# Start-up of the first aggregation, spacing of the layer-0 norm pipeline, and placement of the mix transposes in the slot schedule

A Trainium2 kernel in raw Bass, reviewed for correctness before it was run.

## The reference

~~~python
import numpy as np
import jax
import jax.numpy as jnp
def _softmax(x, axis=-1):
    return jax.nn.softmax(x, axis=axis)
def _gelu(x):
    return jax.nn.gelu(x, approximate=True)
def _silu(x):
    return jax.nn.silu(x)
def _sigmoid(x):
    return jax.nn.sigmoid(x)
def _layernorm(x, axis=-1, eps=1e-05):
    m = jnp.mean(x, axis=axis, keepdims=True)
    v = jnp.var(x, axis=axis, keepdims=True)
    return (x - m) / jnp.sqrt(v + eps)
def _scatter_add(tgt, idx, src, axis=0):
    return tgt.at[idx].add(src)
def _segment_sum(src, seg, n):
    return jax.ops.segment_sum(src, seg, n)
kernel_name = 'mk_adj_resnorm_d4_adj_r2_2fde83'
def setup_inputs(seed: int=0):
    np.random.seed(seed)
    _w = jnp.asarray
    def _rec_inputs():
        import jax
        import jax.numpy as jnp
        _gk = jax.random.key(seed)
        x = 7.22e-05 + 1 * jax.random.normal(jax.random.fold_in(_gk, 1), (16, 512, 128), jnp.float32)
        _a = jax.random.bernoulli(jax.random.fold_in(_gk, 2), 0.00390625, (512, 512))
        _a = jnp.logical_or(_a, jnp.eye(512, dtype=bool))
        _af = _a.astype(jnp.float32)
        _af = _af * jax.random.uniform(jax.random.fold_in(_gk, 3), (512, 512), jnp.float32, 0.05, 1)
        adj = _af
        return (x, adj)
    x, adj = _rec_inputs()
    def _L0_gnn_setup():
        import jax, jax.numpy as jnp
        import numpy as np
        B, N, F_IN, F_OUT = (8, 4096, 128, 128)
        EPS = 1e-12
        key = jax.random.key(seed)
        k1, k2, k3, k4 = jax.random.split(key, 4)
        x = jax.random.normal(k1, (B, N, F_IN), dtype=jnp.float32)
        adj = jax.random.uniform(k2, (N, N), dtype=jnp.float32)
        weight = jax.random.normal(k3, (F_IN, F_OUT), dtype=jnp.float32) * 0.05
        bias = jax.random.normal(k4, (F_OUT,), dtype=jnp.float32) * 0.05
        return {'x': x, 'adj': adj, 'weight': weight, 'bias': bias}
    _L0_gnn_all = _L0_gnn_setup()
    _L0_gnn_in = {k: v for k, v in _L0_gnn_all.items() if k in ('weight', 'bias')}
    del _L0_gnn_all
    def _L1_gnn_setup():
        import jax, jax.numpy as jnp
        import numpy as np
        B, N, D = (32, 512, 128)
        TIME_STEP = 5
        key = jax.random.key(seed)
        ks = jax.random.split(key, 12)
        s2 = 1.0 / np.sqrt(2 * D)
        s1 = 1.0 / np.sqrt(D)
        return {'input': jax.random.normal(ks[0], (B, N, D), jnp.float32), 'in_matrix': jax.random.uniform(ks[1], (N, N), jnp.float32), 'out_matrix': jax.random.uniform(ks[2], (N, N), jnp.float32), 'w3_w': jax.random.normal(ks[3], (D, 2 * D), jnp.float32) * s2, 'w3_b': jnp.zeros((D,), jnp.float32), 'u3_w': jax.random.normal(ks[4], (D, D), jnp.float32) * s1, 'u3_b': jnp.zeros((D,), jnp.float32), 'w4_w': jax.random.normal(ks[5], (D, 2 * D), jnp.float32) * s2, 'w4_b': jnp.zeros((D,), jnp.float32), 'w5_w': jax.random.normal(ks[6], (D, 2 * D), jnp.float32) * s2, 'w5_b': jnp.zeros((D,), jnp.float32), 'u5_w': jax.random.normal(ks[7], (D, D), jnp.float32) * s1, 'u5_b': jnp.zeros((D,), jnp.float32), 'time_step': TIME_STEP}
    _L1_gnn_all = _L1_gnn_setup()
    _L1_gnn_in = {k: v for k, v in _L1_gnn_all.items() if k in ('w3_w', 'w3_b', 'u3_w', 'u3_b', 'w4_w', 'w4_b', 'w5_w', 'w5_b', 'u5_w', 'u5_b')}
    del _L1_gnn_all
    def _L2_gnn_setup():
        import jax, jax.numpy as jnp
        import numpy as np
        B, N, C_IN, C_OUT = (8, 1024, 128, 128)
        key = jax.random.key(seed)
        k1, k2, k3 = jax.random.split(key, 3)
        x = jax.random.normal(k1, (B, N, C_IN), dtype=jnp.float32)
        adj = jax.random.uniform(k2, (N, N), dtype=jnp.float32)
        W = jax.random.normal(k3, (C_OUT, C_IN), dtype=jnp.float32) * (1.0 / np.sqrt(C_IN))
        b = jnp.zeros((C_OUT,), dtype=jnp.float32)
        return {'x': x, 'adj': adj, 'W': W, 'b': b}
    _L2_gnn_all = _L2_gnn_setup()
    _L2_gnn_in = {k: v for k, v in _L2_gnn_all.items() if k in ('W', 'b')}
    del _L2_gnn_all
    def _L3_gnn_setup():
        import jax, jax.numpy as jnp
        import numpy as np
        NEG = -9000000000000000.0
        key = jax.random.key(seed)
        k1, k2, k3, k4 = jax.random.split(key, 4)
        B, N, F_in, F_out, MAX_E = (8192, 16, 128, 128, 128)
        inp = jax.random.normal(k1, (B, N, F_in), dtype=jnp.float32)
        adj = jax.random.uniform(k2, (N, N), dtype=jnp.float32)
        limit = 1.414 * np.sqrt(6.0 / (F_in + F_out))
        W = jax.random.uniform(k3, (2, F_in, F_out), dtype=jnp.float32, minval=-limit, maxval=limit)
        e = jnp.ones((1, MAX_E), dtype=jnp.float32)
        stdv = 1.0 / np.sqrt(F_out)
        bias = jax.random.uniform(k4, (F_out,), dtype=jnp.float32, minval=-stdv, maxval=stdv)
        return {'input': inp, 'adj': adj, 'W': W, 'e': e, 'bias': bias}
    _L3_gnn_all = _L3_gnn_setup()
    _L3_gnn_in = {k: v for k, v in _L3_gnn_all.items() if k in ('W', 'e', 'bias')}
    del _L3_gnn_all
    return {'x': x, 'adj': adj, 'L0_gnn_weight': _L0_gnn_in['weight'], 'L0_gnn_bias': _L0_gnn_in['bias'], 'L1_gnn_w3_w': _L1_gnn_in['w3_w'], 'L1_gnn_w3_b': _L1_gnn_in['w3_b'], 'L1_gnn_u3_w': _L1_gnn_in['u3_w'], 'L1_gnn_u3_b': _L1_gnn_in['u3_b'], 'L1_gnn_w4_w': _L1_gnn_in['w4_w'], 'L1_gnn_w4_b': _L1_gnn_in['w4_b'], 'L1_gnn_w5_w': _L1_gnn_in['w5_w'], 'L1_gnn_w5_b': _L1_gnn_in['w5_b'], 'L1_gnn_u5_w': _L1_gnn_in['u5_w'], 'L1_gnn_u5_b': _L1_gnn_in['u5_b'], 'L2_gnn_W': _L2_gnn_in['W'], 'L2_gnn_b': _L2_gnn_in['b'], 'L3_gnn_W': _L3_gnn_in['W'], 'L3_gnn_e': _L3_gnn_in['e'], 'L3_gnn_bias': _L3_gnn_in['bias']}
def reference(x, adj, L0_gnn_weight, L0_gnn_bias, L1_gnn_w3_w, L1_gnn_w3_b, L1_gnn_u3_w, L1_gnn_u3_b, L1_gnn_w4_w, L1_gnn_w4_b, L1_gnn_w5_w, L1_gnn_w5_b, L1_gnn_u5_w, L1_gnn_u5_b, L2_gnn_W, L2_gnn_b, L3_gnn_W, L3_gnn_e, L3_gnn_bias):
    import jax
    import jax.numpy as jnp
    def _L0_gnn_ref(x, adj, weight, bias):
        import jax, jax.numpy as jnp
        import numpy as np
        B, N, F_IN, F_OUT = (8, 4096, 128, 128)
        EPS = 1e-12
        y = jnp.einsum('nm,bmf->bnf', adj, x)
        y = y + x
        y = jnp.einsum('bnf,fo->bno', y, weight) + bias
        norm = jnp.sqrt(jnp.sum(y * y, axis=2, keepdims=True))
        y = y / jnp.maximum(norm, EPS)
        return y
    def _L1_gnn_ref(input, in_matrix, out_matrix, w3_w, w3_b, u3_w, u3_b, w4_w, w4_b, w5_w, w5_b, u5_w, u5_b, time_step):
        import jax, jax.numpy as jnp
        import numpy as np
        B, N, D = (32, 512, 128)
        TIME_STEP = 5
        def step(h, _):
            m_in = jnp.einsum('nm,bmd->bnd', in_matrix, h)
            m_out = jnp.einsum('nm,bmd->bnd', out_matrix, h)
            av = jnp.concatenate([m_in, m_out], axis=-1)
            u3 = h @ u3_w.T + u3_b
            z = jax.nn.sigmoid(av @ w3_w.T + w3_b + u3)
            r = jax.nn.sigmoid(av @ w4_w.T + w4_b + u3)
            hv = jnp.tanh(av @ w5_w.T + w5_b + (r * h @ u5_w.T + u5_b))
            h = (1.0 - z) * h + z * hv
            return (h, None)
        h, _ = jax.lax.scan(step, input, None, length=time_step)
        return h
    def _L2_gnn_ref(x, adj, W, b):
        import jax, jax.numpy as jnp
        import numpy as np
        B, N, C_IN, C_OUT = (8, 1024, 128, 128)
        n = x.shape[1]
        A_hat = adj + jnp.eye(n, dtype=adj.dtype)
        d = jnp.sum(A_hat, axis=-1) ** (-0.5)
        A_norm = d[:, None] * A_hat * d[None, :]
        out = jnp.einsum('nm,bmc->bnc', A_norm, x)
        out = jnp.einsum('bnc,oc->bno', out, W) + b
        return out
    def _L3_gnn_ref(input, adj, W, e, bias):
        import jax, jax.numpy as jnp
        import numpy as np
        NEG = -9000000000000000.0
        h0 = jnp.einsum('bnf,fg->bng', input, W[0])
        h1 = jnp.einsum('bnf,fg->bng', input, W[1])
        m = adj > 0
        idx = jnp.cumsum(m.reshape(-1).astype(jnp.int32)) - 1
        vals = e[0][idx].reshape(adj.shape)
        A = jnp.where(m, vals, jnp.float32(NEG))
        A = jax.nn.softmax(A, axis=1)
        M = jnp.eye(adj.shape[0], dtype=A.dtype)
        out = jnp.einsum('ij,bjg->big', A * M, h0) + jnp.einsum('ij,bjg->big', A * (1.0 - M), h1)
        return out + bias[None, None, :]
    x = _layernorm(x + _L0_gnn_ref(x, adj, L0_gnn_weight, L0_gnn_bias), axis=-1)
    x = _layernorm(x + _L1_gnn_ref(x, adj, adj, L1_gnn_w3_w, L1_gnn_w3_b, L1_gnn_u3_w, L1_gnn_u3_b, L1_gnn_w4_w, L1_gnn_w4_b, L1_gnn_w5_w, L1_gnn_w5_b, L1_gnn_u5_w, L1_gnn_u5_b, 5), axis=-1)
    x = _layernorm(x + _L2_gnn_ref(x, adj, L2_gnn_W, L2_gnn_b), axis=-1)
    x = _layernorm(x + _L3_gnn_ref(x, adj, L3_gnn_W, L3_gnn_e, L3_gnn_bias), axis=-1)
    return x
_drawn_inputs = setup_inputs
def setup_inputs(seed=0):
    import zlib
    import numpy as np
    out = dict(_drawn_inputs(seed))
    spreads = {'L1_gnn_w3_b': (0.0, 0.33),
     'L1_gnn_u3_b': (0.0, 0.295),
     'L1_gnn_w4_b': (0.0, 0.8),
     'L1_gnn_w5_b': (0.0, 0.1),
     'L1_gnn_u5_b': (0.0, 0.1),
     'L2_gnn_b': (0.0, 0.1),
     'L3_gnn_e': (1.0, 0.6)}
    factors = {'L0_gnn_bias': 7.12}
    for name, (base, spread) in spreads.items():
        noise = np.random.default_rng([zlib.crc32(name.encode()), seed]).standard_normal(out[name].shape)
        drawn = base * np.exp(spread * noise) if base else spread * noise
        out[name] = jnp.asarray(drawn.astype(out[name].dtype))
    for name, factor in factors.items():
        out[name] = (out[name] * factor).astype(out[name].dtype)
    return out
~~~

## The kernel before

This version passed the check below.

Parts that the change does not touch are left out, as marked.

~~~python
from contextlib import ExitStack
import concourse.bass as bass
from concourse import mybir
P = 128
B, N, D = 16, 512, 128
T = N // P
STEPS = 5
EPS_NORM, EPS_LN = 1e-12, 1e-5
NEG = -9000000000000000.0
LOWEST = -3.0e38
COUNT_CAP = 200.0
F32 = mybir.dt.float32
F32R = mybir.dt.float32r
BF16 = mybir.dt.bfloat16
I32 = mybir.dt.int32
ALU = mybir.AluOpType
ACT = mybir.ActivationFunctionType
L0, L2, L3 = 0, STEPS + 1, STEPS + 2
UNITS = B * (STEPS + 3)
LAST = B * STEPS
AFTER = B * (STEPS + 1)
LOOP_FROM = 3 * B
LOOPS = STEPS - 3
STATE_LAG = 4
LAGS = {"turn": (0, 0, 0, 0), "add": (2, 1, None, None), "stats": (2, 1, 1, 1), "norm": (4, 3, 2, 2), "split": (5, 4, 12, None),
        "cross": (5, None, 12, None), "back": (6, None, 13, None)}
RING = 8
IN_STEP = 10
SLOTS = UNITS + 1 + LAGS["norm"][3] + 1
def stage(u):
    return u // B
def is_step(u):
    return B <= u < AFTER
def is_inner(u):
    return B <= u < LAST
def turn_lag(u):
    if is_inner(u):
        return STATE_LAG
    if stage(u) == L0:
        return 2
    if not is_step(u):
        return 1
    k = u - LAST
    return STATE_LAG + k // 4 if k <= IN_STEP else k - 5
def lag(what, u):
    if what == "add" and B - 2 <= u < B:
        return 1
    return LAGS[what][0 if stage(u) == L0 else 1 if is_step(u) else stage(u) - L2 + 2]
NORMED = sorted((u for u in range(UNITS) if not is_inner(u)), key=lambda u: (u + turn_lag(u), -u))
ADDED = [*range(B - 3), B - 2, B - 3, B - 1]
SPLIT = sorted((u for u in NORMED if stage(u) != L3), key=lambda u: u + turn_lag(u) + lag("split", u))
def norms_at(s, what):
    return [u for u in NORMED if lag(what, u) is not None and u + turn_lag(u) + lag(what, u) == s]
def by_dve(n):
    return T // 2 if stage(n) == L0 or is_step(n) and n - LAST >= IN_STEP - 2 else 0
SHARED = [u for u in NORMED if by_dve(u)]
HALVES = (slice(0, T // 2), slice(T // 2, T))
ADJ_AT = 9
BEFORE_AT = 2
OWNER_AT = 4
WEIGHTS_AT = 13
CHOSEN_AT = [B + 8 + 3 * k for k in range(T)]
LATE_AT = [at + 2 for at in CHOSEN_AT]
VALUE_AT = [at + 2 for at in CHOSEN_AT]
SUM_AT = VALUE_AT[-1] + 2
WHOLE_AT = SUM_AT + 2
L2_AT = WHOLE_AT + T
assert L2_AT + T < LOOP_FROM
DIAG_AT = LAST
DIAG_EXP_AT = AFTER + 3
EXP_AT = AFTER + 5
INV_AT = EXP_AT + T
MIX_AT = EXP_AT + T
assert MIX_AT + T <= UNITS - B
def turns_at(s):
    found = []
    if is_inner(s - STATE_LAG):
        found.append(("state", s - STATE_LAG))
    if s == ADJ_AT:
        found.append(("adj", 0))
    if MIX_AT <= s < MIX_AT + T:
        found.append(("mix", s - MIX_AT))
    found += [("back", u) for u in norms_at(s, "cross")]
    if s == BEFORE_AT:
        found.append(("before", 0))
    if s == OWNER_AT:
        found.append(("owner", 0))
    if WEIGHTS_AT <= s < WEIGHTS_AT + 2:
# ... lines 89 to 93 left out
    found += [("result", u) for u in norms_at(s, "turn") if is_step(u)]
    return found
TURNS = [x for s in range(SLOTS) for x in turns_at(s)]
TURN_NO = {x: i for i, x in enumerate(TURNS)}
def read_by_act(turn):
    return turn[0] == "back" and stage(turn[1]) == L0
def reads(k):
    return sum(read_by_act(x) == read_by_act(TURNS[k]) for x in TURNS[:k + 1])
def nth(order, u):
# ... lines 103 to 105 left out
def graph_layers(nc, x, adj, w0, b0, w3, b3, u3, ub3, w4, b4, w5, b5, u5, ub5, w2, b2, wl3, e, bl3, mix_dram, d_dram, out):
    with ExitStack() as ctx:
        def sb(name, shape, dt=F32):
            return ctx.enter_context(nc.sbuf_tensor(name, shape, dt))
        def sem(name):
            return ctx.enter_context(nc.semaphore(name))
        def bank(name):
            return ctx.enter_context(nc.psum_tensor(name, [P, N], F32))
# ... lines 114 to 119 left out
        with nc.sbuf_tensor("mix", [P, T, N], F32) as mix:
            pass
        eye_hi = sb("eye_hi", [P, T, N], F32R)
        with nc.sbuf_tensor("chosen", [P, T, N], F32R) as chosen:
            pass
        with ExitStack() as again:
            _, d_cols = (again.enter_context(nc.sbuf_tensor(n, [P, w], F32)) for n, w in (("above_d_cols", (T - 1) * N), ("d_cols", N)))
        eye_lo = sb("eye_lo", [P, T, N], F32R)
        later = sb("later", [P, T, N])
        with nc.sbuf_tensor("rows", [P, T, N], F32) as rows:
            pass
        with nc.sbuf_tensor("share_rows", [P, 2, N], F32) as share_rows:
# ... lines 132 to 134 left out
        with nc.sbuf_tensor("agg_all", [P, 2, N], F32) as agg_all:
# ... lines 136 to 140 left out
        W_R, W_ZR, W_H, U_GATE, U_CAND = range(5)
# ... lines 142 to 144 left out
        with ExitStack() as again:
            _, owner_hi, owner_lo = (again.enter_context(nc.sbuf_tensor(n, [P, w * P], t))
# ... lines 147 to 154 left out
        B_R, B_Z, B_H = range(3)
# ... lines 156 to 167 left out
        SHARE_DIAG, SHARE_REST = range(2)
# ... lines 169 to 245 left out
            with eng.Fori(0, LOOPS * B, B) as done:
                for s in range(LOOP_FROM, LOOP_FROM + B):
                    slot(s, lambda v: v + done)
            for s in range(LOOP_FROM + LOOPS * B, SLOTS):
                slot(s, lambda v: v)
        block = ctx.enter_context(nc.Block())
        @block.sync
        def _(sp):
            def col(v):
                return v.rearrange("(d o) -> d o", o=1)
            def row(v):
                return v.rearrange("(o d) -> o d", o=1)
            def load_x(b):
                sp.dma_start(res[:, b, :, :], x[b].rearrange("(p t) d -> p t d", t=T)).then_inc(x_in[b], 16)
            for t in range(T):
                sp.dma_start(rows[:, t, :], adj.rearrange("(p t) m -> t p m", t=T)[t]).then_inc(adj_in[t], 16)
            load_x(0)
            sp.dma_start(w_all[:, W_L0, :], w0).then_inc(first_in, 16)
            sp.dma_start(bias_rows[:, C_L0, :], row(b0).to_broadcast([P, D])).then_inc(first_in, 16)
            for b in range(1, 4):
                load_x(b)
            for src, at in ((w3, RAW_W3), (w4, RAW_W4), (w5, RAW_W5)):
                sp.dma_start(raw[:, at:at + 2 * D], src).then_inc(param_in, 16)
            sp.dma_start(raw[:, RAW_U3:RAW_U3 + D], u3).then_inc(param_in, 16)
            sp.dma_start(raw[:, RAW_U5:RAW_U5 + D], u5).then_inc(param_in, 16)
            load_x(4)
            sp.dma_start(raw2, w2).then_inc(param_in, 16)
            for b, at in ((b2, C_L2), (bl3, C_L3)):
                sp.dma_start(bias_rows[:, at, :], row(b).to_broadcast([P, D])).then_inc(param_in, 16)
            for i, v in enumerate((b3, b4, b5, ub3, ub5)):
                sp.dma_start(bias_raw[:, i:i + 1], col(v)).then_inc(param_in, 16)
            sp.dma_start(e_col[:, :], e.rearrange("o k -> k o")).then_inc(param_in, 16)
            sp.dma_start(e_last[:, :], e[0:1, P - 1:P].to_broadcast([P, 1])).then_inc(param_in, 16)
            for b in range(5, B):
                load_x(b)
            sp.wait_ge(eye_lo_made, T)
            sp.dma_start(adj_hi[:, :, :].bitcast(F32), eye_hi[:, :, :].bitcast(F32)).then_inc(adj_copied, 16)
            sp.dma_start(adj_lo[:, :, :].bitcast(F32), eye_lo[:, :, :].bitcast(F32)).then_inc(adj_copied, 16)
            sp.wait_ge(late_added, T)
            sp.dma_start(later[:, :, :], adj.rearrange("(p t) m -> p t m", t=T)).then_inc(rows_again, 16)
            sp.wait_ge(max_made, T)
            sp.dma_start(mix_dram.rearrange("(p t) m -> p t m", t=T), mix[:, :, :]).then_inc(mix_stored, 16)
            sp.dma_start(w_all[:, W_SELF, :], wl3[0]).then_inc(last_in, 16)
            sp.dma_start(w_all[:, W_L3, :], wl3[1]).then_inc(last_in, 16)
# ... lines 290 to 292 left out
            sp.wait_ge(d_stored, 16)
            sp.wait_ge(turned, TURN_NO["value", T - 1] + 1)
            sp.dma_start(d_cols[:, :], d_dram[0:1, :].to_broadcast([P, N])).then_inc(d_cols_in, 16)
            cells = mix_dram.rearrange("n m -> (n m)")[0:N * N:N + 1].rearrange("(p t) -> p t", t=T)
# ... lines 297 to 308 left out
            sp.wait_ge(shares_stored, 16)
            sp.wait_ge(gate_done, AFTER)
            sp.wait_ge(cand_done, AFTER - B)
            sp.dma_start(share_rows[:, :, :], mix_dram[0:2, :].rearrange("(o a) n -> o a n", o=1)
                         .to_broadcast([P, 2, N])).then_inc(share_rows_in, 16)
            for u in range(UNITS - B, UNITS - 1):
                wait_normed(sp, u)
                sp.dma_start(out[u % B].rearrange("(p t) d -> p t d", t=T), res[:, u % B, :, :]).then_inc(stored, 16)
            sp.wait_ge(last_normed, 1)
            sp.dma_start(out[B - 1].rearrange("(p t) d -> p t d", t=T), res[:, B - 1, :, :]).then_inc(stored, 16)
            sp.wait_ge(stored, 16 * B)
        PARAMS = 15 * 16
        @block.scalar
        def _(act):
            act.wait_ge(const_made, consts)
            act.activation(exp_sum[:, 0:1], neg[:, :], ACT.Sigmoid)
            for t in range(T):
                if t == T - 1:
                    act.wait_ge(x_in[0], 16)
                    act.activation(nat_hi[:, 0, :, :], res[:, 0, :, :], ACT.Copy).then_inc(x_hi_made, 1)
                act.wait_ge(eye_turned, t + 1)
                act.activation(eye_hi[:, :, t * P:(t + 1) * P], prep_ps[t][:, :].rearrange("p (k i) -> p k i", k=T),
                               ACT.Copy).then_inc(eye_hi_made, 1)
            for b in range(1, 3):
                act.wait_ge(x_in[b], 16)
                act.activation(nat_hi[:, b, :, :], res[:, b, :, :], ACT.Copy).then_inc(x_hi_made, 1)
            def norm(n, first, end):
                i = NORMED.index(n)
                act.wait_ge(rstd_made, i + 1)
                act.wait_ge(shift_made, i + 1)
                summed = sums(n)
                for t in range(first, end):
                    last = act.activation(res[:, n % B, t, :], summed[:, t, :], ACT.Identity,
# ... lines 342 to 344 left out
            def slot(s, ahead):
                k = s - 1 - MIX_AT
                if 0 <= k < T:
                    n = TURN_NO["mix", k]
                    act.wait_ge(turned, n + 1)
                    act.wait_ge(agg_done, AFTER)
                    act.activation(adj_hi[:, k, :], turn_ps[n % 2][:, :], ACT.Copy).then_inc(mix_hi_made, 1)
                u = s - 2
# ... lines 353 to 358 left out
                for n in norms_at(s, "split"):
                    if stage(n) != L3:
                        wait_normed(act, n)
                        act.activation(nat_hi[:, n % B, :, :], res[:, n % B, :, :], ACT.Copy).then_inc(split_hi_made, 1)
                for n in norms_at(s, "back"):
                    if stage(n) == L0:
# ... lines 365 to 370 left out
                if s < UNITS - B:
                    act.wait_ge(agg_done, ahead(s + 1))
                    if s >= 2:
                        act.wait_ge(gate_done, ahead(s - 1))
# ... lines 375 to 393 left out
                if is_step(s):
                    if s == B:
                        act.wait_ge(turned, TURN_NO["adj", 0] + 1)
                    if s > B:
                        act.wait_ge(gate_done, ahead(s))
                    act.wait_ge(turn_read_act, min(s - B + 1, B) if s < 2 * B else B)
                    if s >= 2 * B:
                        act.wait_ge(state_made, ahead(s - 2 * B + 1))
# ... lines 402 to 412 left out
                if is_inner(u):
                    k = TURN_NO["state", u]
                    act.wait_ge(turned, ahead(k + 1))
                    act.wait_ge(agg_done, ahead(u + 1))
                    act.activation(nat_hi[:, u % B, :, :], turn_ps[k % 2][:, :].rearrange("p (t d) -> p t d", t=T),
                                   ACT.Copy).then_inc(state_hi_made, 1)
# ... lines 419 to 435 left out
                if s + 3 < B:
                    act.wait_ge(x_in[s + 3], 16)
                    act.activation(nat_hi[:, s + 3, :, :], res[:, s + 3, :, :], ACT.Copy).then_inc(x_hi_made, 1)
                if s == ADJ_AT:
                    n = TURN_NO["adj", 0]
# ... lines 441 to 479 left out
        def _(pool):
# ... lines 481 to 492 left out
            pool.memset(cap[:, :], COUNT_CAP).then_inc(const_made, 1)
            pool.memset(half[:, :], -0.5).then_inc(const_made, 1)
            pool.memset(lowest[:, :], LOWEST).then_inc(const_made, 1)
            pool.iota(kk_int, [[1, P]], base=1, channel_multiplier=0).then_inc(const_made, 1)
            pool.iota(kcol_int[:, :], [[1, 1]], base=1, channel_multiplier=1).then_inc(const_made, 1)
            pool.wait_ge(const_made, consts)
            def slot(s, ahead):
# ... lines 500 to 506 left out
                for n in norms_at(s, "turn"):
                    if stage(n) == L0:
                        r = length[:, n % 4, :]
                        pool.wait_ge(squared, T * (n + 1))
                        link(pool.tensor_scalar(r, r, EPS_NORM ** 2, None, ALU.max))
                        pool.tensor_tensor(r, r, half[:, :], ALU.pow).then_inc(length_made, 1)
                for n in norms_at(s, "stats"):
                    i = NORMED.index(n)
                    if n >= UNITS - 2:
                        pool.wait_ge(eps_added, n - UNITS + 3)
                        pool.tensor_tensor(rstd[:, i % RING, :], mean_var[:, i % RING, :, 1], half[:, :],
                                           ALU.pow).then_inc(rstd_made, 1)
# ... lines 519 to 528 left out
                    link(pool.tensor_scalar(r, r, EPS_LN, None, ALU.add))
                    pool.tensor_tensor(rstd[:, i % RING, :], r, half[:, :], ALU.pow).then_inc(rstd_made, 1)
                    pool.wait_ge(rstd_made, i + 1)
                    pool.tensor_tensor(back, back, rstd[:, i % RING, :], ALU.mult).then_inc(shift_made, 1)
                if s == SUM_AT + 2:
                    pool.wait_ge(row_sum_made, T)
                    link(pool.tensor_scalar(row_sum[:, :], row_sum[:, :], 1.0, None, ALU.add))
                    pool.tensor_tensor(row_d[:, :], row_sum[:, :], half[:, :], ALU.pow).then_inc(row_d_made, 1)
                if s == DIAG_AT:
                    pool.wait_ge(max_made, T)
# ... lines 539 to 542 left out
        def _(dve):
# ... lines 544 to 548 left out
            def last_norm(i):
                mean, var = (mean_var[:, i % RING, :, j:j + 1] for j in range(2))
                for h, (ps, part) in enumerate(zip(last_sums(), HALVES)):
                    if h == 0:
                        dve.wait_ge(gate_done, UNITS)
                    else:
                        dve.wait_ge(half_done, 1)
                    for t in range(part.start, part.stop):
                        last = dve.bn_stats(stats[:, i % 4, t, :], ps[:, t - part.start, :])
                last.then_inc(statted, 1)
                dve.wait_ge(statted, i + 1)
                for t in range(T):
                    last = dve.bn_aggr(mean_var[:, i % RING, t, :], stats[:, i % 4, t, :])
                last.then_inc(aggregated, 1)
                dve.wait_ge(aggregated, i + 1)
                dve.tensor_scalar(var, var, EPS_LN, None, ALU.add).then_inc(eps_added, 1)
                for ps, part in zip(last_sums(), HALVES):
                    link(dve.tensor_tensor(res[:, B - 1, part, :], ps, mean[:, part, :].to_broadcast([P, T // 2, D]),
                                           ALU.subtract))
                dve.wait_ge(rstd_made, i + 1)
                dve.tensor_tensor(res[:, B - 1, :, :], res[:, B - 1, :, :],
                                  rstd[:, i % RING, :, None].to_broadcast([P, T, D]), ALU.mult).then_inc(last_normed, 1)
            def x_lo(b):
                dve.wait_ge(x_hi_made, b + 1)
                dve.tensor_tensor(nat_lo[:, b, :, :], res[:, b, :, :], nat_hi[:, b, :, :].bitcast(F32),
                                  ALU.subtract).then_inc(x_lo_made, 1)
            dve.memset(zeros[:, :].bitcast(F32), 0.0).then_inc(zeros_made, 1)
            for t in range(T):
                dve.wait_ge(adj_in[t], 16)
                dve.tensor_scalar(mask[:, t * N:(t + 1) * N], rows[:, t, :], 0.0, None, ALU.is_gt).then_inc(mask_made, 1)
                if t == T - 1:
                    x_lo(0)
                dve.wait_ge(eye_hi_made, t + 1)
                cols = slice(t * P, (t + 1) * P)
                dve.tensor_tensor(eye_lo[:, :, cols], prep_ps[t][:, :].rearrange("p (k i) -> p k i", k=T),
                                  eye_hi[:, :, cols].bitcast(F32), ALU.subtract).then_inc(eye_lo_made, 1)
            for b in range(1, 3):
                x_lo(b)
            def slot(s, ahead):
                def turn_of(*key):
                    dve.wait_ge(turned, TURN_NO[key] + 1)
                    return turn_ps[TURN_NO[key] % 2]
                for n in norms_at(s, "back"):
                    if stage(n) == L2:
                        if n == AFTER:
                            dve.wait_ge(share_rows_in, 16)
                        dve.tensor_tensor(feat[:, n % B, :], turn_of("back", n)[:, :], share_rows[:, SHARE_DIAG, :],
                                          ALU.mult).then_inc(turn_read, 1)
                k = s - 1 - MIX_AT
                if 0 <= k < T:
                    dve.wait_ge(mix_hi_made, k + 1)
                    dve.tensor_tensor(adj_lo[:, k, :], turn_ps[TURN_NO["mix", k] % 2][:, :],
                                      adj_hi[:, k, :].bitcast(F32), ALU.subtract).then_inc(turn_read, 1)
                if s == BEFORE_AT + 1:
                    link(dve.tensor_copy(kk, kk_int))
                    link(dve.tensor_copy(kcol[:, :], kcol_int[:, :]))
                    dve.tensor_copy(before[:, :], turn_of("before", 0)[:, 0:1]).then_inc(turn_read, 1)
                    dve.wait_ge(turn_read, reads(TURN_NO["before", 0]))
                    link(dve.tensor_tensor(upto[:, :], before[:, :], count[:, T * N - 1:T * N], ALU.add))
                    link(dve.tensor_scalar(owner, kk, before[:, 0:1], None, ALU.is_gt))
# ... lines 609 to 614 left out
                if s == OWNER_AT + 1:
# ... lines 616 to 618 left out
                    dve.scalar_tensor_tensor(out=owner_lo[:, :], in0=ps, scalar=e_col[:, 0:1],
                                             in1=owner_hi[:, :].bitcast(F32), op0=ALU.mult,
                                             op1=ALU.subtract).then_inc(turn_read, 1)
                k = s - WEIGHTS_AT - 1
                if 0 <= k < 2:
# ... lines 624 to 627 left out
                    dve.tensor_tensor(w_lo[:, w, :], ps[:, 0:cols].rearrange("p (a d) -> p a d", d=D),
                                      w_hi[:, w, :].bitcast(F32), ALU.subtract).then_inc(turn_read, 1)
                if s - 1 in CHOSEN_AT:
                    k = CHOSEN_AT.index(s - 1)
                    dve.tensor_scalar(chosen[:, k, :], turn_of("chosen", k)[:, :], kcol[:, 0:1], None,
                                      ALU.is_equal).then_inc(turn_read, 1)
                if s - 1 in VALUE_AT:
                    k = VALUE_AT.index(s - 1)
                    dve.wait_ge(late_added, k + 1)
                    dve.tensor_tensor_reduce(out=mix[:, k, :], in0=mix[:, k, :], in1=turn_of("value", k)[:, :],
                                             scale=1.0, scalar=LOWEST, op0=ALU.add, op1=ALU.max,
                                             accum_out=row_max[:, k:k + 1]).then_inc(turn_read, 1)
                    dve.wait_ge(turn_read, reads(TURN_NO["value", k]))
                    dve.tensor_scalar(row_max[:, k:k + 1], row_max[:, k:k + 1], -1.0, None, ALU.mult).then_inc(max_made, 1)
                for n in sorted(norms_at(s, "add"), key=lambda n: stage(n) == L0 and n < B - 2):
# ... lines 643 to 650 left out
                    else:
                        dve.tensor_tensor(res[:, b, :, :], turn_of("result", n)[:, :].rearrange("p (t d) -> p t d", t=T),
                                          res[:, b, :, :], ALU.add).then_inc(turn_read, 1)
                if AFTER <= s < UNITS:
                    wait_normed(dve, s - B)
# ... lines 656 to 713 left out
                if is_inner(u):
                    dve.wait_ge(state_hi_made, ahead(u - B + 1))
                    dve.tensor_tensor(nat_lo[:, u % B, :, :],
                                      turn_ps[TURN_NO["state", u] % 2][:, :].rearrange("p (t d) -> p t d", t=T),
                                      nat_hi[:, u % B, :, :].bitcast(F32), ALU.subtract).then_inc(turn_read, 1)
                for n in norms_at(s, "stats"):
                    i = NORMED.index(n)
# ... lines 721 to 723 left out
                    if is_step(n):
                        dve.wait_ge(turn_read, reads(TURN_NO["result", n]))
                    elif n < B:
                        dve.wait_ge(rows_read, nth(ADDED, n))
# ... lines 728 to 741 left out
                for n in norms_at(s, "split"):
                    if stage(n) != L3:
                        dve.wait_ge(split_hi_made, nth(SPLIT, n))
                        dve.tensor_tensor(nat_lo[:, n % B, :, :], res[:, n % B, :, :],
                                          nat_hi[:, n % B, :, :].bitcast(F32), ALU.subtract).then_inc(split_lo_made, 1)
                if s + 3 < B:
                    x_lo(s + 3)
                if s == ADJ_AT:
                    dve.wait_ge(adj_hi_made, 1)
                    for k in range(T):
                        own = slice(k * P, (k + 1) * P)
                        last = dve.tensor_tensor(adj_lo[:, k, own], turn_ps[TURN_NO["adj", 0] % 2][:, own],
                                                 adj_hi[:, k, own].bitcast(F32), ALU.subtract)
                    last.then_inc(turn_read, 1)
                if s == 0:
                    dve.wait_ge(const_made, consts)
# ... lines 758 to 760 left out
                if s in LATE_AT:
# ... lines 762 to 766 left out
                    dve.scalar_tensor_tensor(out=mix[:, k, :], in0=late[:, cells], scalar=e_last[:, 0:1],
                                             in1=mix[:, k, :], op0=ALU.mult, op1=ALU.add).then_inc(late_added, 1)
                k = s - WHOLE_AT
                if 0 <= k < T:
# ... lines 771 to 787 left out
                if s == INV_AT:
# ... lines 789 to 793 left out
                    dve.tensor_tensor(shares[:, SHARE_DIAG, :], diag[:, :], shares[:, SHARE_REST, :],
                                      ALU.mult).then_inc(shares_made, 1)
                if UNITS - B <= s < UNITS:
                    if s == UNITS - B:
                        dve.wait_ge(agg_hi_made, s)
                        dve.wait_ge(share_rows_in, 16)
                    dve.wait_ge(agg_done, s + 1)
                    dve.wait_ge(gate_done, s - 1)
                    dve.tensor_tensor(agg_all[:, s % 2, :], agg_ps[s % 2][:, :], share_rows[:, SHARE_REST, :],
                                      ALU.mult).then_inc(agg_hi_made, 1)
            run(dve, slot)
        @block.tensor
        def _(pe):
            pe.wait_ge(zeros_made, 1)
            for ps in layer_ps + layer_ps:
                pe.matmul(ps[:, :].rearrange("p (t d) -> p t d", t=T), zeros[:, :],
                          zeros[:, :].rearrange("p (o d) -> p o d", o=1).to_broadcast([P, T, D]), start=True,
                          stop=True).then_inc(bits_set, 1)
            pe.wait_ge(ident_made, 1)
            def turn_rows(to, m, k):
                for t in range(T):
                    last = pe.transpose(to[:, t * P:(t + 1) * P], m[:, t, k:k + T * (P - 1) + 1:T], ident[:, :])
                return last
            for t in range(T):
                pe.wait_ge(adj_in[t], 16)
                for k in range(T):
                    block = prep_ps[t][:, k * P:(k + 1) * P]
                    last = pe.transpose(block, rows[:, t, k:k + T * (P - 1) + 1:T], ident[:, :])
                    if k == t:
                        last = pe.matmul(block, ident[:, :], ident[:, :], start=False, stop=True,
                                         skip_group_check=True)
                last.then_inc(eye_turned, 1)
            def product(ps, w, hi, lo, start, stop):
                pe.matmul(ps, w_hi[:, w, :], hi, start=start, stop=False, skip_group_check=True)
                pe.matmul(ps, w_lo[:, w, :], hi, start=False, stop=False, skip_group_check=True)
                return pe.matmul(ps, w_hi[:, w, :], lo, start=False, stop=stop, skip_group_check=True)
            def by_rows(ps, m, w, stop):
                for t in range(T):
                    last = pe.matmul(ps[:, t * P:(t + 1) * P], m[:, t * P:(t + 1) * P], w_all[:, w, :], start=False,
                                     stop=stop, skip_group_check=True)
                return last
            def layer(u):
                ps = layer_ps[u % 4]
                w = {L0: W_L0, L2: W_L2, L3: W_L3}[stage(u)]
                if u == 0:
                    pe.wait_ge(first_in, 32)
                if u == AFTER:
                    pe.wait_ge(w_hi_made, 1)
                if u == UNITS - B:
                    pe.wait_ge(last_in, 32)
                if u < B:
                    pe.wait_ge(bias_seeded, u + 1)
                else:
                    pe.wait_ge(seeded, u - AFTER + 1)
                if u == UNITS - 1:
                    pe.wait_ge(turn_read, reads(TURN_NO["back", u - B]))
                    halves = layer_ps[u % 4], agg_ps[(u + 1) % 2]
                    for m, at in ((feat[:, B - 1, :], W_SELF), (agg_all[:, u % 2, :], W_L3)):
                        if at == W_L3:
                            pe.wait_ge(agg_hi_made, u + 1)
                        for h, half_ps in enumerate(halves):
                            for t in range(HALVES[h].start, HALVES[h].stop):
                                cols = slice(t * P, (t + 1) * P)
                                last = pe.matmul(half_ps[:, cols], m[:, cols], w_all[:, at, :], start=False,
                                                 stop=at == W_L3, skip_group_check=True)
                            if at == W_L3:
                                last.then_inc((gate_done, half_done)[h], 1)
                    return
                if stage(u) == L3:
                    pe.wait_ge(turn_read, reads(TURN_NO["back", u - B]))
                    by_rows(ps, feat[:, u % B, :], W_SELF, False)
                pe.wait_ge(agg_hi_made, u + 1)
                by_rows(ps, agg_all[:, u % 2, :], w, True).then_inc(gate_done, 1)
            def candidate(u, ahead):
                if u >= B + 2:
                    pe.wait_ge(cand_made, ahead(u - 2 - B + 1))
                else:
                    pe.wait_ge(rows_read, nth(ADDED, u - 2))
                product(cand_ps[u % 2][:, :], W_H, agg_hi[:, u % 2, :], agg_lo[:, u % 2, :], True, False)
            def slot(s, ahead):
                if s < UNITS:
                    if s < B:
                        if s:
                            pe.wait_ge(x_lo_made, s + 1)
                    elif 2 * B <= s < AFTER:
                        pe.wait_ge(turn_read, ahead(reads(TURN_NO["state", s - B])))
                    else:
                        pe.wait_ge(split_lo_made, nth(SPLIT, s - B))
                    if is_step(s - 2):
                        pe.wait_ge(agg_lo_made, ahead(s - 2 - B + 1))
                    elif s >= 2:
                        pe.wait_ge(agg_hi_made, s - 1)
                    if s == B:
                        pe.wait_ge(turn_read, reads(TURN_NO["adj", 0]))
                    if s == AFTER:
                        pe.wait_ge(l2_lo_made, T)
                    m_hi, m_lo = (adj_hi, adj_lo) if is_step(s) or stage(s) == L3 else (eye_hi, eye_lo)
                    b, ps = s % B, agg_ps[s % 2][:, :]
                    if s == 0:
                        pe.wait_ge(eye_lo_made, 1)
                        pe.wait_ge(eye_hi_made, T)
                        pe.wait_ge(x_hi_made, 1)
                        for k in range(T):
                            pe.matmul(ps, nat_hi[:, b, k, :], m_hi[:, k, :], start=(k == 0), stop=False)
                        pe.wait_ge(x_lo_made, 1)
                        for k in range(T):
                            pe.matmul(ps, nat_lo[:, b, k, :], m_hi[:, k, :], start=False, stop=False)
                        pe.wait_ge(eye_lo_made, T)
                        for k in range(T):
                            last = pe.matmul(ps, nat_hi[:, b, k, :], m_lo[:, k, :], start=False, stop=(k == T - 1))
                    else:
                        for k in range(T):
                            if s == AFTER + B:
                                pe.wait_ge(turn_read, reads(TURN_NO["mix", k]))
                            pe.matmul(ps, nat_hi[:, b, k, :], m_hi[:, k, :], start=(k == 0), stop=False)
                            pe.matmul(ps, nat_hi[:, b, k, :], m_lo[:, k, :], start=False, stop=False)
                            last = pe.matmul(ps, nat_lo[:, b, k, :], m_hi[:, k, :], start=False, stop=(k == T - 1))
                    last.then_inc(agg_done, 1)
                u = s - 2
                if is_step(u):
                    pe.wait_ge(reset_lo_made, ahead(u - B + 1))
                    product(cand_ps[u % 2][:, :], U_CAND, reset_hi[:, :], reset_lo[:, :], False, True).then_inc(cand_done, 1)
                u = s - 1
                gate = gate_ps[u % 2][:, :]
                parts = agg_hi[:, u % 2, :], agg_lo[:, u % 2, :]
                if is_step(u):
                    if is_step(u - 2):
                        pe.wait_ge(z_made, ahead(u - 2 - B + 1))
                    else:
                        pe.wait_ge(rows_read, nth(ADDED, u - 4))
                    if u == B:
                        pe.wait_ge(turn_read, reads(TURN_NO["weights", 1]))
                    pe.wait_ge(feat_lo_made, ahead(u - B + 1))
                    product(gate, U_GATE, feat_hi[:, :], feat_lo[:, :], True, False)
                    pe.wait_ge(agg_lo_made, ahead(u - B + 1))
                    product(gate, W_R, *parts, False, True).then_inc(gate_done, 1)
                    if u >= B + 2:
                        candidate(u, ahead)
                elif 0 <= u < UNITS:
                    layer(u)
                for kind, i in turns_at(s):
                    k = TURN_NO[kind, i]
                    to = turn_ps[k % 2]
                    if k >= 2:
                        if read_by_act(TURNS[k - 2]):
                            pe.wait_ge(turn_read_act, reads(k - 2))
                        if k - 1 > sum(map(read_by_act, TURNS[:k - 1])):
                            pe.wait_ge(turn_read, ahead(sum(not read_by_act(x) for x in TURNS[:k - 1])))
                    if kind in ("state", "result"):
                        pe.wait_ge(state_made, ahead(i - B + 1))
# ... lines 944 to 972 left out
                    elif kind == "value":
                        pe.wait_ge(turn_read, reads(TURN_NO["chosen", i]))
                        pe.matmul(to[:, :], owner_hi[:, :], chosen[:, i, :], start=True, stop=False)
                        last = pe.matmul(to[:, :], owner_lo[:, :], chosen[:, i, :], start=False, stop=True)
# ... lines 977 to 980 left out
                if is_step(u):
                    pe.wait_ge(r_made, ahead(u - B + 1))
                    product(gate, W_ZR, *parts, False, True).then_inc(z_done, 1)
            run(pe, slot)
_INS = ['x', 'adj', 'L0_gnn_weight', 'L0_gnn_bias', 'L1_gnn_w3_w', 'L1_gnn_w3_b', 'L1_gnn_u3_w', 'L1_gnn_u3_b',
        'L1_gnn_w4_w', 'L1_gnn_w4_b', 'L1_gnn_w5_w', 'L1_gnn_w5_b', 'L1_gnn_u5_w', 'L1_gnn_u5_b', 'L2_gnn_W',
        'L2_gnn_b', 'L3_gnn_W', 'L3_gnn_e', 'L3_gnn_bias']
def kernel(**inputs):
# ... lines 989 to 993 left out
    for name in _INS:
        a = np.ascontiguousarray(inputs[name])
        arrays[f"in_{name}"] = a
        args.append(nc.dram_tensor(f"in_{name}", a.shape, mybir.dt.from_np(a.dtype), kind="ExternalInput").ap())
    args.append(nc.dram_tensor("mix_rows", (N, N), F32, kind="Internal").ap())
    args.append(nc.dram_tensor("d_cols_row", (1, N), F32, kind="Internal").ap())
    args.append(nc.dram_tensor("out", (B, N, D), F32, kind="ExternalOutput").ap())
# ... lines 1001 to 1004 left out
~~~

## The change

The change shortens the start of the kernel and evens out the slots after it. `x[0]` is loaded between the adjacency chunks, the first aggregation is computed in two column halves as soon as two chunks are turned and split, and two of the four mask passes move behind the first splits. The stats, norm, split, cross and back work of layer-0 units after `LAST_PROMPT` is spread over later slots, one extra slot per unit. The mix transposes start one slot later, clear of the last step result and of the slot that computes the inverse sums.

~~~diff
--- before.py
+++ after.py
@@ -24,8 +24,9 @@
 STATE_LAG = 4
 LAGS = {"turn": (0, 0, 0, 0), "add": (2, 1, None, None), "stats": (2, 1, 1, 1), "norm": (4, 3, 2, 2), "split": (5, 4, 12, None),
         "cross": (5, None, 12, None), "back": (6, None, 13, None)}
 RING = 8
+LAST_PROMPT = 10
 IN_STEP = 10
 SLOTS = UNITS + 1 + LAGS["norm"][3] + 1
 def stage(u):
     return u // B
@@ -44,8 +45,10 @@
     return STATE_LAG + k // 4 if k <= IN_STEP else k - 5
 def lag(what, u):
     if what == "add" and B - 2 <= u < B:
         return 1
+    if stage(u) == L0 and what in ("stats", "norm", "split", "cross", "back"):
+        return LAGS[what][0] + max(0, u - LAST_PROMPT)
     return LAGS[what][0 if stage(u) == L0 else 1 if is_step(u) else stage(u) - L2 + 2]
 NORMED = sorted((u for u in range(UNITS) if not is_inner(u)), key=lambda u: (u + turn_lag(u), -u))
 ADDED = [*range(B - 3), B - 2, B - 3, B - 1]
 SPLIT = sorted((u for u in NORMED if stage(u) != L3), key=lambda u: u + turn_lag(u) + lag("split", u))
@@ -69,9 +72,9 @@
 DIAG_AT = LAST
 DIAG_EXP_AT = AFTER + 3
 EXP_AT = AFTER + 5
 INV_AT = EXP_AT + T
-MIX_AT = EXP_AT + T
+MIX_AT = EXP_AT + T + 1
 assert MIX_AT + T <= UNITS - B
 def turns_at(s):
     found = []
     if is_inner(s - STATE_LAG):
@@ -257,10 +260,11 @@
                 return v.rearrange("(o d) -> o d", o=1)
             def load_x(b):
                 sp.dma_start(res[:, b, :, :], x[b].rearrange("(p t) d -> p t d", t=T)).then_inc(x_in[b], 16)
             for t in range(T):
+                if t == T // 2:
+                    load_x(0)
                 sp.dma_start(rows[:, t, :], adj.rearrange("(p t) m -> t p m", t=T)[t]).then_inc(adj_in[t], 16)
-            load_x(0)
             sp.dma_start(w_all[:, W_L0, :], w0).then_inc(first_in, 16)
             sp.dma_start(bias_rows[:, C_L0, :], row(b0).to_broadcast([P, D])).then_inc(first_in, 16)
             for b in range(1, 4):
                 load_x(b)
@@ -322,9 +326,9 @@
         def _(act):
             act.wait_ge(const_made, consts)
             act.activation(exp_sum[:, 0:1], neg[:, :], ACT.Sigmoid)
             for t in range(T):
-                if t == T - 1:
+                if t == 1:
                     act.wait_ge(x_in[0], 16)
                     act.activation(nat_hi[:, 0, :, :], res[:, 0, :, :], ACT.Copy).then_inc(x_hi_made, 1)
                 act.wait_ge(eye_turned, t + 1)
                 act.activation(eye_hi[:, :, t * P:(t + 1) * P], prep_ps[t][:, :].rearrange("p (k i) -> p k i", k=T),
@@ -572,19 +576,24 @@
                 dve.wait_ge(x_hi_made, b + 1)
                 dve.tensor_tensor(nat_lo[:, b, :, :], res[:, b, :, :], nat_hi[:, b, :, :].bitcast(F32),
                                   ALU.subtract).then_inc(x_lo_made, 1)
             dve.memset(zeros[:, :].bitcast(F32), 0.0).then_inc(zeros_made, 1)
-            for t in range(T):
+            def mask_rows(t):
                 dve.wait_ge(adj_in[t], 16)
                 dve.tensor_scalar(mask[:, t * N:(t + 1) * N], rows[:, t, :], 0.0, None, ALU.is_gt).then_inc(mask_made, 1)
-                if t == T - 1:
+            for t in range(T):
+                if t < 2:
+                    mask_rows(t)
+                if t == 1:
                     x_lo(0)
                 dve.wait_ge(eye_hi_made, t + 1)
                 cols = slice(t * P, (t + 1) * P)
                 dve.tensor_tensor(eye_lo[:, :, cols], prep_ps[t][:, :].rearrange("p (k i) -> p k i", k=T),
                                   eye_hi[:, :, cols].bitcast(F32), ALU.subtract).then_inc(eye_lo_made, 1)
-            for b in range(1, 3):
-                x_lo(b)
+            x_lo(1)
+            x_lo(2)
+            mask_rows(2)
+            mask_rows(3)
             def slot(s, ahead):
                 def turn_of(*key):
                     dve.wait_ge(turned, TURN_NO[key] + 1)
                     return turn_ps[TURN_NO[key] % 2]
@@ -813,17 +822,40 @@
             def turn_rows(to, m, k):
                 for t in range(T):
                     last = pe.transpose(to[:, t * P:(t + 1) * P], m[:, t, k:k + T * (P - 1) + 1:T], ident[:, :])
                 return last
-            for t in range(T):
+            def turn_chunk(t):
                 pe.wait_ge(adj_in[t], 16)
                 for k in range(T):
                     block = prep_ps[t][:, k * P:(k + 1) * P]
                     last = pe.transpose(block, rows[:, t, k:k + T * (P - 1) + 1:T], ident[:, :])
                     if k == t:
                         last = pe.matmul(block, ident[:, :], ident[:, :], start=False, stop=True,
                                          skip_group_check=True)
                 last.then_inc(eye_turned, 1)
+            def first_sums(half, part):
+                cols = slice(half * (N // 2), (half + 1) * (N // 2))
+                x, m = (nat_lo if part == 1 else nat_hi), (eye_lo if part == 2 else eye_hi)
+                for k in range(T):
+                    last = pe.matmul(agg_ps[0][:, cols], x[:, 0, k, :], m[:, k, cols], start=part == 0 and k == 0,
+                                     stop=part == 2 and k == T - 1)
+                return last
+            for t in range(3):
+                turn_chunk(t)
+            pe.wait_ge(eye_lo_made, 1)
+            pe.wait_ge(eye_hi_made, 2)
+            pe.wait_ge(x_hi_made, 1)
+            first_sums(0, 0)
+            turn_chunk(3)
+            pe.wait_ge(x_lo_made, 1)
+            first_sums(0, 1)
+            pe.wait_ge(eye_lo_made, 2)
+            first_sums(0, 2)
+            pe.wait_ge(eye_hi_made, T)
+            first_sums(1, 0)
+            first_sums(1, 1)
+            pe.wait_ge(eye_lo_made, T)
+            first_sums(1, 2).then_inc(agg_done, 1)
             def product(ps, w, hi, lo, start, stop):
                 pe.matmul(ps, w_hi[:, w, :], hi, start=start, stop=False, skip_group_check=True)
                 pe.matmul(ps, w_lo[:, w, :], hi, start=False, stop=False, skip_group_check=True)
                 return pe.matmul(ps, w_hi[:, w, :], lo, start=False, stop=stop, skip_group_check=True)
@@ -870,12 +902,11 @@
                 else:
                     pe.wait_ge(rows_read, nth(ADDED, u - 2))
                 product(cand_ps[u % 2][:, :], W_H, agg_hi[:, u % 2, :], agg_lo[:, u % 2, :], True, False)
             def slot(s, ahead):
-                if s < UNITS:
+                if 0 < s < UNITS:
                     if s < B:
-                        if s:
-                            pe.wait_ge(x_lo_made, s + 1)
+                        pe.wait_ge(x_lo_made, s + 1)
                     elif 2 * B <= s < AFTER:
                         pe.wait_ge(turn_read, ahead(reads(TURN_NO["state", s - B])))
                     else:
                         pe.wait_ge(split_lo_made, nth(SPLIT, s - B))
@@ -888,27 +919,14 @@
                     if s == AFTER:
                         pe.wait_ge(l2_lo_made, T)
                     m_hi, m_lo = (adj_hi, adj_lo) if is_step(s) or stage(s) == L3 else (eye_hi, eye_lo)
                     b, ps = s % B, agg_ps[s % 2][:, :]
-                    if s == 0:
-                        pe.wait_ge(eye_lo_made, 1)
-                        pe.wait_ge(eye_hi_made, T)
-                        pe.wait_ge(x_hi_made, 1)
-                        for k in range(T):
-                            pe.matmul(ps, nat_hi[:, b, k, :], m_hi[:, k, :], start=(k == 0), stop=False)
-                        pe.wait_ge(x_lo_made, 1)
-                        for k in range(T):
-                            pe.matmul(ps, nat_lo[:, b, k, :], m_hi[:, k, :], start=False, stop=False)
-                        pe.wait_ge(eye_lo_made, T)
-                        for k in range(T):
-                            last = pe.matmul(ps, nat_hi[:, b, k, :], m_lo[:, k, :], start=False, stop=(k == T - 1))
-                    else:
-                        for k in range(T):
-                            if s == AFTER + B:
-                                pe.wait_ge(turn_read, reads(TURN_NO["mix", k]))
-                            pe.matmul(ps, nat_hi[:, b, k, :], m_hi[:, k, :], start=(k == 0), stop=False)
-                            pe.matmul(ps, nat_hi[:, b, k, :], m_lo[:, k, :], start=False, stop=False)
-                            last = pe.matmul(ps, nat_lo[:, b, k, :], m_hi[:, k, :], start=False, stop=(k == T - 1))
+                    for k in range(T):
+                        if s == AFTER + B:
+                            pe.wait_ge(turn_read, reads(TURN_NO["mix", k]))
+                        pe.matmul(ps, nat_hi[:, b, k, :], m_hi[:, k, :], start=(k == 0), stop=False)
+                        pe.matmul(ps, nat_hi[:, b, k, :], m_lo[:, k, :], start=False, stop=False)
+                        last = pe.matmul(ps, nat_lo[:, b, k, :], m_hi[:, k, :], start=False, stop=(k == T - 1))
                     last.then_inc(agg_done, 1)
                 u = s - 2
                 if is_step(u):
                     pe.wait_ge(reset_lo_made, ahead(u - B + 1))
~~~

## The check

The check is the build for the chip, then a run in the instruction-level simulator with its race detector on. The run must end, and the outputs must be finite and agree with the reference within bounds. The ways it can end:

A. it passes
B. a data race: two accesses to the same memory (SBUF, PSUM or DRAM) that nothing orders, a PSUM bank conflict among them
C. a semaphore race: a wait that different increments can meet, or an increment or clear that is not ordered with a wait and can change what the wait sees
D. deadlock or hang: instructions wait on each other for ever, whether the build finds the cycle, the simulator stops, or the run times out
E. NaN or inf turns up in an output or on the way
F. wrong values: finite, but they differ from the reference by more than the check allows
G. a read of memory that was never written or still holds another tile's data, or an access out of bounds
H. the build refuses the kernel: no space, an operand or instruction that the hardware rules do not allow, or a check of the builder such as low-precision accumulation
I. the chip stops the program with an error

## The review, before the run

**Turn banks around slot 109 (least trusted).** `turn_ps[k % 2]` is shared by all turns. PE frees a bank by counting: turn k waits for `turn_read` to reach the number of DVE-read turns in `TURNS[:k - 1]`. This is sound only if DVE reads turns in `TURNS` order.

- `EXP_AT` = 101, so `MIX_AT` = 106 and mix 0..3 are turned in slots 106..109. The assert (110 <= 112) holds.
- Layer-2 cross is u + 1 + 12, so back 96 is turned in slot 109. Before the change mix 3 was in slot 108, and the two never met.
- `turns_at` lists mix before back. `TURNS` therefore runs mix 3 (j), back 96 (j+1), back 97 (j+2, slot 110).
- Both are read in DVE slot 110: back 96 because 96 + 1 + 13 = 110, mix 3 because `k = s - 1 - MIX_AT` = 3. DVE's `slot` runs the `norms_at(s, "back")` loop first and the mix subtraction second, the reverse of `TURNS`.

Let c be the count through mix 3. Back 97 reuses mix 3's bank and waits for `turn_read >= c`. DVE stands at c-1 after mix 2. The back 96 read raises it to c, and only the mix 3 read raises it to c+1. PE is thus released by the wrong read and may transpose over the bank that `adj_lo[:, 3, :]` is still computed from. ACT's copy into `adj_hi[:, 3, :]` reaches PE only through that same DVE read, so it is unordered too.

Other edges into PE slot 110 do not appear to help. `agg_hi_made` 110 is ACT's slot 109 copy. The split wait for unit 94 is DVE slot 107. `seeded` and the normed wait for unit 97 appear to come from earlier slots (partly in lines left out). The wait for c+1 comes with back 98 in slot 111, so slot 112's use of `adj_lo` is ordered, but back 97's write is not.

**Old pairs.** Mix 0 with result 95 in slot 105 was read mix first, then add, matching `TURNS`.

**Slot 27.** It now holds state 23, back 15 and chosen 1. Chosen 1 waits for the state 23 read. For the old state 20/chosen 0 pair to count in order, state must be read in its own slot, so this should resolve without a cycle.

**First aggregation.** The first half reads columns 0:256, covered by `eye_hi_made` 2 and `eye_lo_made` 2. The second half waits for T of each. The `eye_lo_made` 1 wait also covers `agg_ps[0]` if it is `prep_ps[0]`, as the old wait suggests. The second `start` clears written-bits over the whole bank but not data (the Trainium skill's PSUM page). The first half is already stopped, so its sums survive. `agg_done` still rises once for unit 0, and `0 < s` skips the duplicate.

**Prologue order.** ACT, DVE and PE waits form no cycle: chunks 0 to 2 need only DMA, `zeros_made` and `ident_made`, and chunk 3 follows a sum that needs chunks 0 and 1 and `x[0]`.

**Late masks.** `mask_rows(2)` and `mask_rows(3)` now read `rows` after the last `eye_lo`. The storage of `rows` is reused. If `agg_all` lay over rows 2 and 3, ACT's unit 0 copy would race with them. The `share_rows` waits suggest the `feat` and `reset` halves lie there, written from slot 16 on. This is a second, smaller suspicion.

**Layer-0 lags.** Unit 15 now has stats at 24, norm 26, split 27, back 28. It is needed at slot 31 for `split_lo_made` and for `turn_read_act` 16. The order of `NORMED` and `SPLIT` is kept, and a ring of 8 suffices. All of it ends before `LOOP_FROM` = 48.

**Numerics.** The same three products are summed in the same order, now in two column halves. Shapes and dtypes are unchanged apart from 256 columns.

Chances: A 0.10, B 0.78, C 0.02, D 0.04, E 0.01, F 0.02, G 0.01, H 0.01, I 0.01.

Forecast: B.

## The result

The version failed with a data race.

~~~text
PsumBankConflict: PSUM bank conflict (core 0): PE WRITE(turn_ps0) and the earlier Activation READ(turn_ps0) both use PSUM bank 6, partitions 0-31, and nothing orders them: the earlier instruction is Activation instruction #876 and engine PE is only synchronized with Activation instructions through #871. Two engines may not access one 2048-byte PSUM bank within the same 32-partition quadrant at the same time, reads included and whether or not their bytes overlap (here partitions 0-127 on Activation and 0-127 on PE): the bank is one single-ported RAM per partition and the hardware does not arbitrate. On trn2 the NEFF runs to completion and NRT reports TRAINIUM_NC_ERROR_TYPE_PSUM_COLLISION (NRT_EXEC_COMPLETED_WITH_ERR, code 1004), a colliding read can return corrupted data and a colliding Activation or DVE write is mostly dropped; measured for every pairing of a PE write, an Activation read or write and a DVE read or write in one block, clean across quadrants and across banks. Order the two with a semaphore wait, or put them on different banks. (neuron-cc's scheduler fences such pairs, in a pass concourse does not run; Tile serializes the accesses to each PSUM bank.)
Prior Instruction I-2281 : ACT Activation wait:S[agg_done]>=96 out=[dt.float32r@adj_hi_set+1536:[[2048, 128], [1, 512]]] in=[dt.float32@turn_ps0_set:[[512, 128], [1, 512]], 0, 1, 0] func=ActivationFunctionType.Copy  update:S[mix_hi_made]++1
Current Instruction I-9086 :  PE Matmult wait:S[normed_act]>=30 out=[dt.float32@turn_ps0_set:[[512, 128], [1, 128]]] in=[dt.float32@ident_set:[[128, 128], [1, 128]], dt.float32@res_set+512:[[8192, 128], [1, 128]]] start_tensor_calc=True stop_tensor_calc=True is_transpose=True tile_size=(128, 128) tile_position=(0, 0) 
~~~

## The repair

A later version passed the same check. Against the failing version:

~~~diff
--- before.py
+++ after.py
@@ -591,29 +591,29 @@
                                   eye_hi[:, :, cols].bitcast(F32), ALU.subtract).then_inc(eye_lo_made, 1)
             x_lo(1)
             x_lo(2)
             mask_rows(2)
             mask_rows(3)
             def slot(s, ahead):
                 def turn_of(*key):
                     dve.wait_ge(turned, TURN_NO[key] + 1)
                     return turn_ps[TURN_NO[key] % 2]
+                k = s - 1 - MIX_AT
+                if 0 <= k < T:
+                    dve.wait_ge(mix_hi_made, k + 1)
+                    dve.tensor_tensor(adj_lo[:, k, :], turn_ps[TURN_NO["mix", k] % 2][:, :],
+                                      adj_hi[:, k, :].bitcast(F32), ALU.subtract).then_inc(turn_read, 1)
                 for n in norms_at(s, "back"):
                     if stage(n) == L2:
                         if n == AFTER:
                             dve.wait_ge(share_rows_in, 16)
                         dve.tensor_tensor(feat[:, n % B, :], turn_of("back", n)[:, :], share_rows[:, SHARE_DIAG, :],
                                           ALU.mult).then_inc(turn_read, 1)
-                k = s - 1 - MIX_AT
-                if 0 <= k < T:
-                    dve.wait_ge(mix_hi_made, k + 1)
-                    dve.tensor_tensor(adj_lo[:, k, :], turn_ps[TURN_NO["mix", k] % 2][:, :],
-                                      adj_hi[:, k, :].bitcast(F32), ALU.subtract).then_inc(turn_read, 1)
                 if s == BEFORE_AT + 1:
                     link(dve.tensor_copy(kk, kk_int))
                     link(dve.tensor_copy(kcol[:, :], kcol_int[:, :]))
                     dve.tensor_copy(before[:, :], turn_of("before", 0)[:, 0:1]).then_inc(turn_read, 1)
                     dve.wait_ge(turn_read, reads(TURN_NO["before", 0]))
                     link(dve.tensor_tensor(upto[:, :], before[:, :], count[:, T * N - 1:T * N], ALU.add))
                     link(dve.tensor_scalar(owner, kk, before[:, 0:1], None, ALU.is_gt))
                     link(dve.scalar_tensor_tensor(out=owner, in0=kk, scalar=upto[:, 0:1], in1=owner,
                                                   op0=ALU.is_le, op1=ALU.mult))
~~~

## Which parts matter

Each of these was run through the same check:

- only the part of the repair at lines 600 to 600 (from `for n in norms_at(s, "back"):`) of the failing version: failed with a data race ("RaceCondition: Single-core race (core 0) / WRITE(adj_lo) without proper synchronization with prior op WRITE(adj_lo) which is DVE instruction #1206, but this WRITE is only synchronized with DVE instructions through #1201. / Prior Instruction I-5083 : DVE TensorTensor wait:S[mix_hi_made]>=1 out=[dt.float32r@adj_lo_set:[[2048, 128], [1, 512]]] in=[dt.float32@turn_ps1_set:[[512, 128], [1, 512]], dt.float32@adj_hi_set:[[2048, 128], [1, 512]]] op=AluOpType.subtract  update:S[turn_read]++1")
- only the part of the repair at lines 606 to 610 (from `k = s - 1 - MIX_AT`) of the failing version: deadlocked ("DeadlockException: Deadlock detected! / simulate(): machine quiescent with 19 timeline(s) still parked — deadlock: /   core 0 I-119: parked on SemWait { wait: SyncWait { sync_type: semaphore, id: 201, ant_name: Some("normed_act"), wait_mode: sem_ge_imm, wait_value: Some(49), wait_reg: None }, receive_overhead_ns: 0 }")

## Why

The fault is a bank handed back on the wrong read. `turn_ps[k % 2]` is shared by all turns, and PE reclaims a bank with `pe.wait_ge(turn_read, ahead(sum(not read_by_act(x) for x in TURNS[:k - 1])))`. That count is computed on the assumption that DVE performs its reads in `TURNS` order.

With `MIX_AT = EXP_AT + T + 1`, `EXP_AT` is 101 and `MIX_AT` is 106. Mix 3 is therefore turned in slot 109. Layer-2 unit 96 is also turned there, since its cross slot is 96 + 1 + 12 = 109. `turns_at` lists mix first, so the order is mix 3, back 96, back 97 (slot 110).

Both reads fall in DVE slot 110. Back 96 has 96 + 1 + 13 = 110, and `k = s - 1 - MIX_AT` gives k = 3. DVE's `slot` runs the "back" loop first and the mix subtraction second. Let c be the number of DVE-read turns through mix 3. Back 97 waits for c; DVE stands at c - 1 after mix 2, and the back 96 read lifts it to c. PE is then free to write mix 3's bank, although neither DVE's mix 3 read nor ACT's copy is ordered before it. In time for back 97, PE could learn of the ACT copy only through DVE's `dve.wait_ge(mix_hi_made, k + 1)` and the increment that follows.

The message names these two instructions:
- ACT writes `adj_hi_set+1536`, which is 3 × 512, so it is mix 3's copy out of `turn_ps0`.
- PE transposes `res_set+512`, the second batch entry. Its wait `S[normed_act]>=30` fits unit 97, which is the thirtieth entry of `NORMED` when the sort is counted out.

PE knows ACT through #871, and the copy is #876.

Before the change, mix 3 was turned in slot 108 and read in slot 109. The two reads did not share a slot.

The repair moves the mix subtraction above the "back" loop. DVE's order then matches `TURNS`: the mix 3 read lifts the count to c, and back 96 lifts it to c + 1. Back 97's wait for c now implies both the DVE read and the ACT copy before it. This cures the fault, because the ordering the code relied on now exists.

The part runs do not isolate one half, since the repair is a move:
- Inserting the block without deleting the old one runs each subtraction twice. The reported race is between two `adj_lo` writes; the prior one waits for `mix_hi_made>=1`, so it is mix 0. That run stops on the duplicate and says nothing about slot 110.
- Deleting without inserting leaves no DVE read of a mix turn. By the code, PE turns mix 0 in slot 106 and mix 1 in slot 107. In slot 108 it needs mix 0's read before turning mix 2, and no instruction supplies it. The parked wait that is printed, `normed_act` at 49, is further downstream: it fits unit 112, the first output to be stored.

The rest of the change is untouched by the repair: the split first aggregation, the later masks, the `x[0]` load, `LAST_PROMPT` and the `MIX_AT` shift. The later version passed with all of it. Setting `MIX_AT` back should also separate the two reads, but that was not run on this version. The evidence does not settle whether DVE's late read of mix 3 would have been reported too, because the run stopped at the first conflict.

## On a chip

Yes, if the accesses overlap. The tool message and the Trainium skill's PSUM page both say that two engines on one bank and quadrant at the same time raise a collision error (status 1004) and that a colliding read can return wrong data. By the code, PE could also overwrite mix 3's bank before DVE has computed `adj_lo[:, 3, :]`; how often the timing would produce either was not shown.

## The review in hindsight

The review forecast B and named the cause. The deciding step was to put both orders side by side for one slot: "`turns_at` lists mix before back", while DVE's slot "runs the `norms_at(s, "back")` loop first and the mix subtraction second". It then counted c - 1, c and c + 1 and found that back 97 is released by back 96's read.

It also said that "ACT's copy into `adj_hi[:, 3, :]` reaches PE only through that same DVE read, so it is unordered too". That is the pair the tool reported, with mix 3 and unit 97 as worked out; that their shared bank is `turn_ps0` comes from the message.

The rival edges into PE slot 110 were checked (`agg_hi_made` at 110, the split wait, the norm wait) and held to be too early. The message agrees, with PE synchronized only through #871.

The second suspicion, that the late `mask_rows` calls might race with reused storage of `rows`, was ranked smaller. The repaired version kept those calls and passed.

## What to carry to other kernels

Where a counting semaphore hands back a shared buffer, check that the reads which raise it to each awaited count are the reads that count was computed from, in the reader's own program order. After moving a slot constant, list every pair of events that now falls in the same slot and compare the producer's order with the consumer's code order. Include readers on a third engine that are ordered only through that consumer's increment.
